# A change to a kernel

A Trainium2 kernel in raw Bass. Each change is traced through the code before it is run; then its result is given, and at the end why.

## The inputs

The reference program's inputs, by name, type and shape:

~~~text
L0_attn_x: float32 [4, 1024, 256]
L0_attn_w_qkv: float32 [768, 256]
L0_attn_w_proj: float32 [256, 256]
L0_attn_b_proj: float32 [256]
L0_attn_q_gamma: float32 [16]
L0_attn_q_beta: float32 [16]
L0_attn_k_gamma: float32 [16]
L0_attn_k_beta: float32 [16]
L0_ffn_w_gate: int32 [768, 256]
L0_ffn_w_up: int32 [768, 256]
L0_ffn_w_down: int32 [256, 768]
L1_attn_w_qkv: float32 [256, 768]
L1_attn_w_out: float32 [256, 256]
L1_attn_head_scales: float32 [8]
L1_ffn_norm_weight: float32 [256]
L1_ffn_router_weight: float32 [16, 256]
L1_ffn_router_bias: float32 [16]
L1_ffn_fc1_weight: float32 [12, 1024, 256]
L1_ffn_fc1_bias: float32 [12, 1024]
L1_ffn_fc2_weight: float32 [12, 256, 1024]
L1_ffn_fc2_bias: float32 [12, 256]
L1_ffn_constant_vectors: float32 [2, 256]
~~~

## The kernel

This version passes the check below. Parts that the changes do not touch are left out, as marked.

~~~python
from contextlib import ExitStack
import numpy as np
import concourse.bass as bass
from concourse import mybir
F32 = mybir.dt.float32
BF16 = mybir.dt.bfloat16
I32 = mybir.dt.int32
U32 = mybir.dt.uint32
ALU = mybir.AluOpType
ACT = mybir.ActivationFunctionType
AX = mybir.AxisListType
P = 128
BATCH, SEQ, DIM = 4, 1024, 256
TOKENS = BATCH * SEQ
TILES = TOKENS // P
TPB = SEQ // P
CD = DIM // P
BLK = 512
TPK = BLK // P
# ... lines 20 to 24 left out
SLOT_COLS = 256 + 4
# ... lines 26 to 38 left out
C_IDENT, C_MASK_Q, C_MASK_K, C_BEFORE, C_COS, C_SIN, C_IOTA, C_DIRS, C_NAMES, C_SPARE = np.cumsum(
# ... lines 40 to 69 left out
    def sb(self, name, shape, dt=F32):
        return self.ctx.enter_context(self.nc.sbuf_tensor(f"{self.phase}_{name}", shape, dt))
# ... lines 72 to 82 left out
    def sb(self, name, shape, dt=F32):
        self.end -= -(-int(np.prod(shape[1:])) * mybir.dt.size(dt) // 32) * 32
        return self.nc.alloc_sbuf_tensor_at(f"{self.phase}_{name}", shape, dt, offset=self.end)
def phase_qkv0(nc, d, keep, stacks, shared):
    with ExitStack() as ctx:
        a = Alloc(nc, ctx, "a")
        const = keep["const"]
# ... lines 90 to 121 left out
        prep = a.sem("prep")
# ... lines 123 to 133 left out
        def _(sp):
# ... lines 135 to 157 left out
            sp.dma_start(const[:], d["constants"]).then_inc(const_in, 16)
# ... lines 159 to 172 left out
        def _(pool):
# ... lines 174 to 178 left out
            def steps(b, lo, hi):
                for k in range(lo, hi):
# ... lines 181 to 186 left out
                    if (not first(b) or m >= 0) and m < TPB:
# ... lines 188 to 192 left out
                        pool.tensor_tensor(out, zs[:, m % 2], tab, ALU.add).then_inc(y_done, 1)
            pipeline(pool, steps, LAG)
        @block.tensor
        def _(pe):
# ... lines 197 to 217 left out
            def turn(b, t):
# ... lines 219 to 290 left out
        def _(dve):
# ... lines 292 to 296 left out
            last.then_inc(prep, 1)
            dve.wait_ge(prep, 1)
            dve.tensor_scalar(wmean[:], wmean[:], 1.0 / D0, None, ALU.mult).then_inc(prep, 1)
            dve.wait_ge(prep, 2)
# ... lines 301 to 306 left out
            dve.tensor_copy(gbs[:, :, half:D0], gb[:, :, 0:half]).then_inc(prep, 1)
            dve.wait_ge(prep, 3)
            for g in (gb, gbs):
                last = dve.tensor_scalar(g[:, 0:2], g[:, 0:2], float(D0) ** -0.5, None, ALU.mult)
            last.then_inc(prep, 1)
            dve.wait_ge(prep, 4)
# ... lines 313 to 315 left out
            for x in range(2):
# ... lines 317 to 319 left out
                dve.tensor_tensor(ropeD[:, :, x], sin, row(gbs, 1), ALU.mult).then_inc(prep, 1)
                dve.tensor_tensor(ropeA[:, :, x], cos, row(gb, 0), ALU.mult)
                dve.tensor_tensor(ropeB[:, :, x], sin, row(gbs, 0), ALU.mult).then_inc(prep, 1)
            dve.wait_ge(prep, 8)
            dve.tensor_tensor(ropeC[:], ropeC[:], ropeD[:], ALU.add).then_inc(rope_made, 1)
            def steps(b, lo, hi):
                for k in range(lo, hi):
                    n = b * TPB + k
                    if k < TPB:
# ... lines 329 to 331 left out
                        dve.tensor_reduce(ss[:, k % 2], sq[:, k % 2].rearrange("p (h c) -> p h c", c=D0), AX.X,
                                          ALU.add).then_inc(red_done, 1)
                    m = k - 1
                    if (not first(b) or m >= 0) and m < TPB:
# ... lines 336 to 339 left out
                        dve.tensor_tensor(zs[:, m % 2], za[:, m % 2], zb[m % 2][:], ALU.add).then_inc(zs_done, 1)
# ... lines 341 to 374 left out
        def sb(name, kb, shape, dt=F32):
            return nc.alloc_sbuf_tensor_at("x_" + name, shape, dt, offset=top + kb * 1024)
# ... lines 377 to 418 left out
class Stacks0:
# ... lines 420 to 425 left out
    def add(self, a, buffers):
# ... lines 427 to 445 left out
def phase_attention0(nc, d, keep, weights, stacks, shared):
    HALVES = SEQ // BLK
    ROUNDS = HALVES * TPB
    UNITS = ROUNDS * G0
# ... lines 450 to 511 left out
    with ExitStack() as ctx:
# ... lines 513 to 605 left out
        def _(pool):
# ... lines 607 to 610 left out
            for i in range(BUFS):
                for r in range(R0):
                    pool.dma_start(kst[i][r * ROWS0 + K:r * ROWS0 + KM].bitcast(F32),
                                   ones[:].to_broadcast([HALVES1, PAIRS0, SEQ])).then_inc(ones_set, 16)
# ... lines 615 to 659 left out
        def _(pe):
# ... lines 661 to 679 left out
            def values(g, R, first, end):
                half, kt = R // TPB, R % TPB
                cols = slice(first * BLK // G0, end * BLK // G0)
                if first == 0:
                    pe.wait_ge(exped, g * UNITS + (R + 1) * G0 + SBANKS)
# ... lines 685 to 692 left out
            def score(g, s):
# ... lines 694 to 701 left out
                if wide(g, s):
# ... lines 703 to 706 left out
                    else:
                        pe.wait_ge(exped, g * UNITS + s - WBANKS + (w < WBANKS) + 1 + SBANKS)
# ... lines 709 to 712 left out
                else:
                    pe.wait_ge(exped, g * UNITS + exps_before(free + 1) + SBANKS)
# ... lines 715 to 723 left out
            def burst(g, k):
                for s in units_of(k):
                    score(g, s)
                for i, at in enumerate(TURN_PLACES):
                    u = HALVES * g + 1 + i
                    if at // SBANKS == k and u < TURNS:
                        pe.wait_ge(exped, g * UNITS + exps_before(at - SBANKS + 1) + SBANKS)
# ... lines 731 to 753 left out
        def _(act):
# ... lines 755 to 768 left out
            def unit(g, s):
                act.wait_ge(scores, g * UNITS + s + 1)
# ... lines 771 to 827 left out
HPS = SEQ // BLK
# ... lines 829 to 839 left out
class Layer0Weights:
# ... lines 841 to 863 left out
    def prepare(self, pool, const, part):
        raw, geo, dot, dot2 = self.raw, self.geo, self.dot, self.dot2
        names = list(self.shapes)
        if part == 0:
            pool.wait_ge(self.w_in, 16 * 6)
            for n in self.WHOLE:
                pool.tensor_scalar(raw[n][:], raw[n][:].bitcast(I32), INT8_SCALE, None, ALU.mult).then_inc(self.scaled, 1)
        if part == 1:
# ... lines 872 to 883 left out
            pool.tensor_tensor(dot2[:], dot[:], geo[:, :, :, 2], ALU.add).then_inc(self.geo_step, 1)
# ... lines 885 to 907 left out
def phase_ffn0(nc, d, keep, weights, shared):
    with ExitStack() as ctx:
        a = Alloc(nc, ctx, "c", weights.alloc)
        const = keep["const"]
# ... lines 912 to 940 left out
        prep, vset = a.sem("prep"), a.sem("vset")
# ... lines 942 to 946 left out
        S = {n: a.sem(n) for n in names}
# ... lines 948 to 996 left out
        def _(pool):
            pool.memset(eps[:], LN_EPS).then_inc(prep, 1)
# ... lines 999 to 1004 left out
            last.then_inc(prep, 1)
            def step(b, h):
                if (now := lagged(b, h, 0)) and not now[2]:
                    n, i, new = now
                    pool.wait_ge(xin_in[i], b * 16 + 16)
                    pool.tensor_tensor(xin[:, i], xin[:, i], bproj[:].unsqueeze(1).to_broadcast([P, TPK, DIM]),
                                       ALU.add).then_inc(shared.biased, 1)
# ... lines 1012 to 1019 left out
        def _(pe):
            def turn(out, src, count):
                for c in range(CD):
                    for t in range(TPK):
                        mm = pe.transpose(out[c][:, t * P:(t + 1) * P], src[:, t, c * P:(c + 1) * P], ident)
                    mm.then_inc(count, 1)
# ... lines 1026 to 1031 left out
            def turn_x2(b, h):
                if now := lagged(b, h, 2):
# ... lines 1034 to 1041 left out
                    turn(TR, x2[:, i], S["x2_turned"])
            def turn_x1(b, h):
                if now := lagged(b, h, 0):
# ... lines 1045 to 1048 left out
                    turn(PG, x1[:, i], S["x1_turned"])
# ... lines 1050 to 1111 left out
        def _(act):
# ... lines 1113 to 1115 left out
            act.wait_ge(prep, 1)
            act.activation(warm[:], eps[:], ACT.Sqrt)
            def deviation(which, i, n, count, done):
                act.wait_ge(S[count], (n + 1) * TPK)
# ... lines 1120 to 1124 left out
            def step(b, h):
# ... lines 1126 to 1141 left out
                if now := lagged(b, h, 2):
                    n, i, new = now
                    act.wait_ge(v_out[i], stored(b, h, 2))
                    if n == 0:
                        act.wait_ge(prep, PREP)
# ... lines 1147 to 1154 left out
                if now := lagged(b, h, 2):
                    n, i, new = now
                    tok = slice(n * BLK, (n + 1) * BLK)
# ... lines 1158 to 1172 left out
        def _(dve):
# ... lines 1174 to 1179 left out
            def moments_of(which, src, n, count, done):
                for t in range(TPK):
                    dve.wait_ge(S[count], n * TPK + t + 1)
# ... lines 1183 to 1207 left out
            def step(b, h):
# ... lines 1209 to 1225 left out
                if now := lagged(b, h, 0):
                    n, i, new = now
                    dve.wait_ge(shared.biased, n + 1)
                    for t in range(TPK):
                        dve.wait_ge(S["projected"], n * TPK + t + 1)
                        dve.tensor_tensor(s1[:, t], xin[:, i, t], PO[t % 2][:, 0:DIM], ALU.add).then_inc(S["summed1"], 1)
# ... lines 1232 to 1245 left out
                for t in range(TPK):
                    if t == TPK // 2 and (other := lagged(b, h, 0)):
                        low_halves(other[0], x1T, [bank[:] for bank in PG], "x1")
                    if now:
                        n, i, new = now
                        dve.wait_ge(S["downed"], n * TPK + t + 1)
                        dve.tensor_tensor(s2[:, t], x1[:, i, t], PO[t % 2][:, 0:DIM], ALU.add).then_inc(S["summed2"], 1)
# ... lines 1253 to 1262 left out
def load_keys1(sp, d, g, q, k, arrived):
    hg, tok = g % HG1, slice(g // HG1 * SEQ, (g // HG1 + 1) * SEQ)
# ... lines 1265 to 1268 left out
def values1(d, b):
    return d["v1"][b * SEQ:(b + 1) * SEQ, :].rearrange("(g p i) c -> g p i c", g=HG1, p=P)
# ... lines 1271 to 1275 left out
TOP_K = 2
SLOTS = E * CAP
SUM_ROWS = TOKENS + CAP
NOWHERE = float(2 * SLOTS)
class Routed:
    def __init__(self, nc, ctx, shared):
        a = Alloc(nc, ctx, "r", shared.alloc)
        self.x3 = a.sb("x3", [P, TILES, DIM])
        self.x3_out, self.last_x3_out = a.sem("x3_out"), a.sem("last_x3_out")
        self.sums_in = [a.sem(f"sums_in{n}") for n in range(BLOCKS)]
    def store(self, eng, d, n, out):
        eng.dma_start(d["sums1"][n * BLK:(n + 1) * BLK, :].rearrange("(t p) c -> p t c", p=P),
                      self.x3[:, n * TPK:(n + 1) * TPK]).then_inc(out, 16)
    def load_sums(self, sp, d, n):
        sp.dma_start(self.x3[:, n * TPK:(n + 1) * TPK].rearrange("p t c -> p (t c)"),
                     d["sums1"][n * BLK:(n + 1) * BLK, :].rearrange("(p t) c -> p (t c)", p=P)).then_inc(self.sums_in[n], 16)
class Routing:
    UNITS = [(0, TPB), (TPB, TPB), (2 * TPB, TPB), (3 * TPB, TPK), (3 * TPB + TPK, TPK)]
# ... lines 1294 to 1297 left out
    SPREAD, SPREAD_FROM = 6, BATCH * HPS - HPS
    PROJECT = (10, 14)
    STATS = (11, 15)
    AGGR = (16, 17)
    VARIANCE, ROOTS, DEVIATION = 18, 20, 21
    NORM = 22
    TURN = (24, 26)
    SEND_COPY = 24
    LOGITS = (27, 28, 29, 30)
    CHOICE = LOGITS[-1]
# ... lines 1308 to 1319 stand in the diff
        a = Alloc(nc, ctx, "e", shared.alloc)
        self.tokens, self.PM, self.max_taken, self.entry = tokens, PM, max_taken, entry
        self.iota = const[:, C_IOTA:C_IOTA + E]
        self.sums = [weights.w1[:, p].rearrange("p i (c n) -> p i c n", n=BLK) for p in range(2)]
        self.shares = [weights.w2[:, p].rearrange("p (i c h) n -> p i c (h n)", i=HPS, c=CD) for p in range(2)]
        self.x3T = self.shares
        self.x2 = a.sb("x2", [P, HPS, TPK, DIM])
# ... lines 1327 to 1330 left out
        self.wrn = a.sb("wrn", [P, CD, E])
        self.br = a.sb("br", [P, E])
        self.nw = a.sb("nw", [P, DIM])
        self.before = a.sb("before", [P, P], BF16)
        self.ones = a.sb("ones", [P, P], BF16)
        self.heads = a.sb("heads", [P, P])
# ... lines 1337 to 1343 stand in the diff
        self.roots = a.sb("roots", [P, 2, TPB])
        self.rroots = a.sb("rroots", [P, 2, TPB])
        self.scaled, self.logits, self.below, self.expd, self.prob = (
            a.sb(n, [P, TPB, E]) for n in ("scaled", "logits", "below", "expd", "prob"))
        self.top, self.total, self.rtotal, self.wsum, self.divisor, self.rwsum = (
            a.sb(n, [P, TPB]) for n in ("top", "total", "rtotal", "wsum", "divisor", "rwsum"))
        self.best = a.sb("best", [P, TPB, 8])
        self.besti = a.sb("besti", [P, TPB, 8], U32)
        self.onehot, self.ranked = (a.sb(n, [P, TPB, TOP_K, E]) for n in ("onehot", "ranked"))
        self.expert, self.rank, self.kept, self.slot, self.place, self.holds, self.moves, self.target, self.weight = (
            a.sb(n, [P, TPB, TOP_K]) for n in ("expert", "rank", "kept", "slot", "place", "holds", "moves", "target", "weight"))
        self.to_slot = a.sb("to_slot", [P, TPB, TOP_K], I32)
        self.scan = [a.sb(f"scan{i}", [P, 2 * self.LEAD + TPB + TPK, E], BF16) for i in range(4)]
        self.carry = a.sb("carry", [P, 2, E], BF16)
        self.sums_in = [a.sem(f"sums_in{i}") for i in range(HPS)]
        self.shares_in = [a.sem(f"shares_in{i}") for i in range(HPS)]
        self.x2_in = [a.sem(f"x2_in{i}") for i in range(HPS)]
        self.totals_in = [a.sem(f"totals_in{i}") for i in range(HPS)]
        self.totals_made = [a.sem(f"totals_made{i}") for i in range(HPS)]
        self.shares_out = [a.sem(f"shares_out{i}") for i in range(HPS)]
        self.spread_made, self.spread_done = a.sem("spread_made"), a.sem("spread_done")
        self.w_in, self.prep, self.seen, self.pool_seen = (a.sem(n) for n in ("w_in", "prep", "seen", "pool_seen"))
        self.var_step = [a.sem(f"var_step{i}") for i in range(2)]
        self.step = [a.sem(f"step{i}") for i in range(2)]
        (self.weighed, self.projected, self.stat, self.aggr, self.rooted, self.unrooted, self.shifted, self.x3_done,
         self.x3_turned, self.logits_ready, self.expd_done, self.counted, self.ranks_ready, self.routed,
         self.xn_done, self.scattered) = (
            a.sem(n) for n in ("weighed", "projected", "stat", "aggr", "rooted", "unrooted", "shifted", "x3_done",
                               "x3_turned", "logits_ready", "expd_done", "counted", "ranks_ready", "routed",
                               "xn_done", "scattered"))
# ... lines 1374 to 1378 left out
    @classmethod
    def at(cls, T, last):
        found = [(u, T - origin) for u, origin in enumerate(cls.ORIGINS) if 0 <= T - origin < cls.TICKS]
        return found + [(len(cls.ORIGINS), k) for k in last.get(T - cls.ORIGINS[-1], ())]
    @classmethod
    def blocks(cls, u):
        first, count = cls.UNITS[u]
        return range(first // TPK, (first + count) // TPK)
    @classmethod
    def block_at(cls, u, k, ticks):
        if k in ticks and ticks.index(k) < len(cls.blocks(u)):
            return cls.blocks(u)[ticks.index(k)]
    @classmethod
    def tiles_at(cls, u, k, first):
        start, count = cls.UNITS[u]
        return range(start + 2 * (k - first), start + 2 * (k - first) + 2) if first <= k < first + count // 2 else ()
    @classmethod
    def parts(cls, u):
        return cls.LOGITS if cls.UNITS[u][1] == TPB else cls.LOGITS[-1:]
    @classmethod
    def part_at(cls, u, k):
        if k in cls.parts(u):
            i, share = cls.parts(u).index(k), cls.UNITS[u][1] // len(cls.parts(u))
            return i, range(i * share, (i + 1) * share), cls.parts_through(u - 1) + i + 1
    @classmethod
    def parts_through(cls, u):
        return sum(len(cls.parts(i)) for i in range(u + 1))
    @classmethod
    def entries(cls, u, k):
        found = []
        for name, ticks in (("project", cls.PROJECT), ("turn", cls.TURN)):
            n = cls.block_at(u, k, ticks)
            if n is not None:
                found.append((name, n))
        if part := cls.part_at(u, k):
            found.append(("logits", u, part[0]))
        if k == cls.SPREAD and cls.blocks(u)[0] >= cls.SPREAD_FROM:
            found.append(("spread", cls.blocks(u)[0]))
# ... lines 1417 to 1422 stand in the diff
        return self.bank("ranks", u)[:, 0, 0:self.UNITS[u][1] * E]
    def free(self, eng, *name):
        n = self.entry[name]
        eng.wait_ge(self.max_taken[n % 2], n // 2 + 1)
    def taken(self, eng, *name):
        n = self.entry[name]
# ... lines 1429 to 1438 left out
    def send_sums(self, sp, outT, g, half):
# ... lines 1440 to 1442 left out
        for j in range(G1):
            rows = slice(j * P // G1, (j + 1) * P // G1)
# ... lines 1445 to 1451 left out
    def store_shares(self, sp, d, g, half):
        sp.wait_ge(self.totals_made[half], g + 1)
        b, hg = g // HG1, g % HG1
        heads, tok = slice(hg * G1, (hg + 1) * G1), slice(b * SEQ + half * BLK, b * SEQ + (half + 1) * BLK)
        sp.dma_start(d["shares1"][heads, tok].rearrange("h (c n) -> h c n", n=self.CUTS), self.totals[:, half])\
          .then_inc(self.shares_out[half], 16)
    def load_shares(self, sp, d, g, half):
# ... lines 1459 to 1462 left out
        heads, tok = slice(hg * G1, (hg + 1) * G1), slice(b * SEQ + half * BLK, b * SEQ + (half + 1) * BLK)
        share = d["shares1"][heads, tok].unsqueeze(1).to_broadcast([G1, D1, BLK])
        to = hg * G1 * D1
        sp.dma_start(self.shares[b % 2][to % P:to % P + G1 * D1, half, to // P], share).then_inc(self.shares_in[half], 16)
    def load_tokens(self, pool, d, b):
        if b > 0:
            pool.wait_ge(self.x3_done, b * TPB)
        for i in range(HPS):
            tok = slice(b * SEQ + i * BLK, b * SEQ + (i + 1) * BLK)
# ... lines 1472 to 1475 left out
    def wait_shares_free(self, sp, b):
        sp.wait_ge(self.logits_ready, self.parts_through(b if b + 1 < BATCH else len(self.UNITS) - 1))
    def fill(self, pe, ident, spare, *name):
        for i in range(self.FILLS.get(name, 0)):
            pe.matmul(spare[:, 0:P], ident, ident, start=True, stop=True)
    def multiply(self, pe, ident, spare, u, k):
        start, count = self.UNITS[u]
        b = start // TPB
        n = self.blocks(u)[0]
        if k == self.SPREAD and n >= self.SPREAD_FROM:
# ... lines 1486 to 1490 left out
        if n is not None:
            self.fill(pe, ident, spare, "project", n)
            out = self.bank("project", n)
            if n == 0:
                pe.wait_ge(self.prep, self.PREP)
            pe.wait_ge(self.weighed, (n + 1) * CD)
            self.free(pe, "project", n)
# ... lines 1498 to 1504 left out
        if n is not None:
            self.fill(pe, ident, spare, "turn", n)
            out = self.bank("turn", n)
            pe.wait_ge(self.x3_done, (n + 1) * TPK)
            self.free(pe, "turn", n)
            for c in range(CD):
                for t in range(TPK):
                    mm = pe.transpose(out[:, c, t * P:(t + 1) * P], self.tokens.x3[:, n * TPK + t, c * P:(c + 1) * P], ident)
            mm.then_inc(self.x3_turned, 1)
        if part := self.part_at(u, k):
            name = ("logits", u, part[0])
            self.fill(pe, ident, spare, *name)
            out = self.bank(*name)
            for n in self.blocks(u):
                self.taken(pe, "turn", n)
# ... lines 1520 to 1526 left out
        if k == self.RANKS:
# ... lines 1528 to 1530 left out
            pe.matmul(out, self.before[:], self.scan[0][:, lead:lead + count].rearrange("p t e -> p (t e)"),
                      start=True, stop=False)
            pe.matmul(out, self.ones[:], self.scan[3][:, lead - 1:lead - 1 + count].rearrange("p t e -> p (t e)"),
                      start=False, stop=False)
            pe.matmul(out, self.ones[:], self.carry[:, u % 2].unsqueeze(1).to_broadcast([P, count, E]), start=False, stop=True)\
              .then_inc(self.ranks_ready, 1)
    def activate(self, act, u, k):
        start, count = self.UNITS[u]
        b, lo = start // TPB, start % TPB
        us = slice(lo, lo + count)
        if k == self.ROOTS:
            if u == 0:
                act.wait_ge(self.prep, self.PREP)
            act.wait_ge(self.var_step[u % 2], u // 2 * 3 + 3)
            act.activation(self.roots[:, 0, us], self.moments[:, us, 1], ACT.Sqrt, bias=self.eps[:, 0:1])
            act.activation(self.roots[:, 1, us], self.meansq[:, us], ACT.Sqrt, bias=self.eps[:, 0:1]).then_inc(self.rooted, 1)
        for tile in self.tiles_at(u, k, self.NORM):
            t = tile % TPB
            act.wait_ge(self.shifted, u + 1)
            act.activation(self.tokens.x3[:, tile], self.x2[:, t // TPK, t % TPK], ACT.Identity,
                           bias=self.shift[:, t:t + 1], scale=self.rroots[:, 0, t:t + 1]).then_inc(self.x3_done, 1)
        n = self.block_at(u, k, self.TURN)
        if n is not None:
            act.wait_ge(self.x3_turned, n + 1)
            act.activation(self.x3T[b % 2][:, n % HPS], self.bank("turn", n)[:], ACT.Copy)\
               .then_inc(self.max_taken[self.entry["turn", n] % 2], 1)
        if k == self.EXPS:
            act.wait_ge(self.step[u % 2], u // 2 * self.STEPS + 3)
            act.activation(self.expd[:, us], self.below[:, us], ACT.Exp).then_inc(self.expd_done, 1)
# ... lines 1560 to 1564 left out
        if half > 0:
            dve.wait_ge(self.spread_done, half)
        shape = list(self.spread.shape)
        dve.tensor_tensor(self.spread[:], self.diagonal[:].unsqueeze(2).to_broadcast(shape),
                          self.totals[:, half].unsqueeze(1).to_broadcast(shape), ALU.mult).then_inc(self.spread_made, 1)
    def choose(self, dve, u, k):
        start, count = self.UNITS[u]
# ... lines 1572 to 1577 stand in the diff
            dve.wait_ge(step, u // 2 * self.STEPS + n)
        for c in range(CD):
            n = self.block_at(u, k - c, self.WEIGH_LAST if u == len(self.UNITS) - 1 else self.WEIGH)
            if n is not None:
                i = n % HPS
                if c == 0:
                    dve.wait_ge(self.sums_in[i], self.SUM_DMAS * HG1 * (b + 1))
                    dve.wait_ge(self.shares_in[i], 16 * (HG1 * (b + 1) - (b == BATCH - 1)))
                sums, shares = self.sums[b % 2][:, i, c], self.shares[b % 2][:, i, c]
                if n >= self.SPREAD_FROM and c == CD - 1:
                    last, others = slice(P - G1 * D1, P), slice(0, P - G1 * D1)
# ... lines 1589 to 1593 left out
        for i, first in enumerate(self.STATS[:len(self.blocks(u))]):
            if first <= k < first + 2:
                n = self.blocks(u)[i]
                if k == first:
                    self.taken(dve, "project", n)
# ... lines 1599 to 1601 left out
        if n is not None:
# ... lines 1603 to 1605 left out
            dve.tensor_tensor(x2, x2, self.bank("project", n)[:], ALU.add)\
               .then_inc(self.max_taken[self.entry["project", n] % 2], 1)
# ... lines 1608 to 1613 left out
        if k == self.VARIANCE:
            dve.wait_ge(self.aggr, start + count)
            dve.tensor_scalar(self.vareps[:, us], self.moments[:, us, 1], LN_EPS, None, ALU.add).then_inc(var_step, 1)
            dve.wait_ge(var_step, u // 2 * 3 + 1)
            dve.reciprocal(self.rvar[:, us], self.vareps[:, us]).then_inc(var_step, 1)
        if k == self.VARIANCE + 1:
            dve.wait_ge(var_step, u // 2 * 3 + 2)
            dve.tensor_tensor(self.meansq[:, us], self.moments[:, us, 1], self.rvar[:, us], ALU.mult).then_inc(var_step, 1)
        if k == self.DEVIATION:
            if u == 0:
                dve.wait_ge(self.prep, self.PREP)
            dve.wait_ge(self.rooted, u + 1)
            dve.reciprocal(self.rroots[:, :, us], self.roots[:, :, us]).then_inc(self.unrooted, 1)
            dve.wait_ge(self.unrooted, u + 1)
# ... lines 1628 to 1641 stand in the diff
            i, ts, through = part
            dve.wait_ge(self.logits_ready, through)
            these = slice(lo + ts[0], lo + ts[-1] + 1)
            dve.tensor_tensor(self.scaled[:, these],
                              self.bank("logits", u, i)[:, 0, ts[0] * E:(ts[-1] + 1) * E].rearrange("p (t e) -> p t e", e=E),
                              self.rroots[:, 1, these].unsqueeze(2).to_broadcast([P, len(ts), E]), ALU.mult)\
               .then_inc(self.max_taken[self.entry["logits", u, i] % 2], 1)
        if k == self.CHOICE + 1:
            for i in range(len(self.parts(u))):
                self.taken(dve, "logits", u, i)
            dve.tensor_tensor(self.logits[:, us], self.scaled[:, us], self.br[:].unsqueeze(1).to_broadcast([P, count, E]), ALU.add)\
               .then_inc(step, 1)
            past(1)
            dve.tensor_reduce(self.top[:, us], self.logits[:, us], AX.X, ALU.max).then_inc(step, 1)
        if k == self.CHOICE + 2:
            past(2)
            dve.tensor_tensor(self.below[:, us], self.logits[:, us], tiles(self.top[:, us]), ALU.subtract).then_inc(step, 1)
        if k == self.EXPS + 1:
            dve.wait_ge(self.expd_done, u + 1)
            dve.tensor_reduce(self.total[:, us], self.expd[:, us], AX.X, ALU.add).then_inc(step, 1)
            past(4)
            dve.reciprocal(self.rtotal[:, us], self.total[:, us]).then_inc(step, 1)
            past(5)
            dve.tensor_tensor(self.prob[:, us], self.expd[:, us], tiles(self.rtotal[:, us]), ALU.mult).then_inc(step, 1)
            past(6)
            dve.sem_inc(self.seen, 1)
        for tile in self.tiles_at(u, k, self.CHOICE + 5):
            t = tile % TPB
            best = dve.max(self.best[:, t], self.prob[:, t])
            if tile == start + count - 1:
# ... lines 1672 to 1674 left out
        if k == self.CHOICE + 8:
            for t in range(lo, lo + count // 2):
                dve.max_index(self.besti[:, t], self.best[:, t], self.prob[:, t])
        if k == self.CHOICE + 9:
            for t in range(lo + count // 2, lo + count):
# ... lines 1680 to 1682 left out
            dve.tensor_copy(self.expert[:, us], self.besti[:, us, 0:TOP_K]).then_inc(step, 1)
        flat = [P, count * TOP_K, E]
        lead = self.SCAN_AT[u]
        if k == self.CHOICE + 10:
            past(9)
            dve.tensor_tensor(self.onehot[:, us].rearrange("p t k e -> p (t k) e"),
                              self.iota.unsqueeze(1).to_broadcast(flat),
                              self.expert[:, us].rearrange("p t k -> p (t k)").unsqueeze(2).to_broadcast(flat), ALU.is_equal)
            dve.tensor_scalar(self.holds[:, us], self.expert[:, us], float(E_COPY), None, ALU.is_ge).then_inc(step, 1)
            past(10)
            dve.tensor_tensor(self.scan[0][:, lead:lead + count], self.onehot[:, us, 0], self.onehot[:, us, 1], ALU.add)\
               .then_inc(step, 1)
        if k == self.CHOICE + 11:
            for i in range(3):
                past(11 + i)
                ahead = lead - (1 << i)
                dve.tensor_tensor(self.scan[i + 1][:, lead:lead + count], self.scan[i][:, lead:lead + count],
                                  self.scan[i][:, ahead:ahead + count], ALU.add).then_inc(step, 1)
            past(14)
            dve.tensor_tensor(self.carry[:, (u + 1) % 2], self.carry[:, u % 2], self.scan[3][:, lead + count - 1], ALU.add)\
               .then_inc(self.counted, 1)
        if k == self.RANKS:
            dve.wait_ge(self.ranks_ready, u + 1)
            ranks = self.ranks_bank(u).rearrange("p (t e) -> p t e", e=E)
            dve.tensor_tensor(self.ranked[:, us, 0], self.onehot[:, us, 0], ranks, ALU.mult)
            dve.tensor_tensor(self.ranked[:, us, 1], self.onehot[:, us, 1], ranks, ALU.mult)\
               .then_inc(self.max_taken[self.entry["ranks", u] % 2], 1)
        if k == self.RANKS + 1:
            self.taken(dve, "ranks", u)
            dve.tensor_reduce(self.rank[:, us], self.ranked[:, us], AX.X, ALU.add).then_inc(step, 1)
            past(15)
            dve.tensor_scalar(self.kept[:, us], self.rank[:, us], float(CAP), None, ALU.is_lt)
            dve.tensor_scalar(self.place[:, us], self.rank[:, us], float(CAP - 1), None, ALU.min).then_inc(step, 1)
        if k == self.RANKS + 2:
            past(16)
            dve.scalar_tensor_tensor(out=self.slot[:, us], in0=self.expert[:, us], scalar=float(CAP), in1=self.place[:, us],
                                     op0=ALU.mult, op1=ALU.add)
            dve.tensor_tensor(self.moves[:, us], self.holds[:, us], self.kept[:, us], ALU.mult)
# ... lines 1721 to 1727 stand in the diff
            dve.scalar_tensor_tensor(out=self.divisor[:, us], in0=self.wsum[:, us], scalar=0.0, in1=self.wsum[:, us],
                                     op0=ALU.is_le, op1=ALU.add).then_inc(step, 1)
# ... lines 1730 to 1737 stand in the diff
        pool.memset(self.ones[:], 1.0)
        pool.memset(self.eps[:], LN_EPS)
        pool.memset(self.carry[:], 0.0)
        for i in range(4):
            last = pool.memset(self.scan[i][:], 0.0)
        last.then_inc(self.prep, 1)
        for j in range(G1):
            pool.wait_ge(self.prep, 1 + 2 * j)
            rows = slice(j * P // G1, (j + 1) * P // G1)
            first = P - (G1 - j) * D1
            pool.memset(self.heads[rows, first:first + D1], 1.0).then_inc(self.prep, 1)
# ... lines 1749 to 1768 stand in the diff
class ExpertWeights:
    def __init__(self, nc, ctx, shared):
        a = Alloc(nc, ctx, "w", shared.alloc)
        self.w1 = a.sb("w1", [P, 2, CD, FFN])
        self.w2 = a.sb("w2", [P, 2, FC, DIM])
        self.b1 = a.sb("b1", [P, 2, FC])
# ... lines 1775 to 1785 left out
def experts(nc, ctx, d, keep, weights, tokens, shared, banks):
# ... lines 1787 to 1791 left out
    ident = keep["const"][:, C_IDENT:C_IDENT + P]
# ... lines 1793 to 1795 left out
    plain = over.sb("plain", [P, PLAIN, ST, SLOT_COLS])
# ... lines 1797 to 1799 left out
    plain_to = over.sb("plain_to", [P, PLAIN, ST], I32)
    share, far = over.sb("share", [P, 2, ST]), over.sb("far", [P, ST])
    coef = over.sb("coef", [P, 2, ST])
    to = over.sb("to", [P, 2, ST], I32)
# ... lines 1804 to 1806 left out
    x = over.sb("x", [P, 2, ST, SLOT_COLS])
# ... lines 1808 to 1814 left out
    LAST = MLPS - 1
# ... lines 1816 to 1820 left out
    sums = tokens.x3
# ... lines 1822 to 1830 left out
    plain_in, plain_step, plain_ready, plain_scaled, name_step, to_ready, y_scaled, y_free, pool_seen, sent = (
        a.sem(n) for n in ("plain_in", "plain_step", "plain_ready", "plain_scaled", "name_step", "to_ready", "y_scaled",
                           "y_free", "pool_seen", "sent"))
# ... lines 1834 to 1849 left out
    def pair(n):
        return slice(n * PAIR, (n + 1) * PAIR)
    def sync(sp):
# ... lines 1853 to 1874 left out
        sp.wait_ge(sent, ALL_ADDS)
        for n in range(BLOCKS):
            if n == BLOCKS // 2:
                sp.wait_ge(gathered, 16 * ST)
            tokens.load_sums(sp, d, n)
# ... lines 1880 to 1886 left out
    def tensor(pe):
        def turn(s, i):
# ... lines 1889 to 1896 left out
        def up(s, i):
# ... lines 1898 to 1900 left out
            for f in range(FC):
                if not (is_first(s, i) and f < 4):
                    pe.wait_ge(h_cut, n * FC + f - 3)
                at = slice(f * P, (f + 1) * P)
# ... lines 1905 to 1909 left out
        def down(n, i, new):
            pe.wait_ge(w2_done, n + 1)
            for t in range(ST):
                if not (new and t < 2):
                    pe.wait_ge(y_done, n * ST + t - 1)
                at = slice(t * P, (t + 1) * P)
# ... lines 1916 to 1924 left out
        def body(s, i):
            turn(s, i)
# ... lines 1927 to 1937 left out
    def scalar(act):
# ... lines 1939 to 1965 left out
        act.activation(warm[:], keep["const"][:, 0:1], ACT.Gelu)
        over_experts(act, body)
        act.wait_ge(sent, ALL_ADDS)
# ... lines 1969 to 1986 left out
    def gpsimd(pool):
        pool.sem_inc(y_free, 2)
        def add(src, index):
            pool.indirect_dma_start(out=d["sums1"], out_offset=bass.IndirectOffsetOnAxis(ap=index.bitcast(U32), axis=0),
                                    in_=src, in_offset=None, bounds_check=SUM_ROWS - 1, oob_is_err=True,
                                    compute_op=ALU.add).then_inc(sent, 16)
        def add_plain(n):
# ... lines 1994 to 1996 left out
            add(plain[:, e, t, 0:DIM], plain_to[:, e, t:t + 1])
        assert PLAIN * ST == LAST + 1
        pool.wait_ge(tokens.x3_out, 16 * (BLOCKS - HPS))
        pool.wait_ge(tokens.last_x3_out, 16 * HPS)
        for n in range(LAST):
            i = n % 2
            if n > 0:
                pool.wait_ge(sent, 16 * (n * (ST + 1) + 1))
                add_plain(n + 1)
                pool.wait_ge(sent, 16 * (n * (ST + 1) + 2))
            pool.wait_ge(to_ready, n + 1)
            for t in range(ST):
                pool.wait_ge(y_scaled, n * ST + t + 1)
                pool.sem_inc(pool_seen, 1)
                add(y[:, i, t], to[:, i, t:t + 1])
            pool.wait_ge(sent, 16 * (n + 1) * (ST + 1) + (16 if n > 0 else -16))
# ... lines 2013 to 2017 left out
        for t in range(ST):
            pool.indirect_dma_start(out=rows[:, t, 0:DIM], out_offset=None, in_=d["sums1"][0:TOKENS, :],
                                    in_offset=bass.IndirectOffsetOnAxis(ap=to[:, LAST % 2, t:t + 1].bitcast(U32), axis=0),
                                    bounds_check=TOKENS - 1, oob_is_err=False).then_inc(gathered, 16)
        pool.wait_ge(gathered, 16 * ST)
        for t in range(ST):
            pool.wait_ge(bias_scaled, t + 1)
            pool.tensor_tensor(rows[:, t, 0:DIM], rows[:, t, 0:DIM], bias[:, t, 0:DIM], ALU.add).then_inc(based, 1)
        for n in range(PAIRS):
            pool.wait_ge(rstd_done, n + 1)
            for t in range(n * PAIR, (n + 1) * PAIR):
                if not act_tile(t):
                    pool.tensor_scalar(sums[:, t], sums[:, t], rstd[:, t:t + 1], shift[:, t:t + 1], ALU.mult, ALU.add)\
                        .then_inc(pool_normed, 1)
        pool.wait_ge(out_done, 16 * BLOCKS)
        for t in range(ST):
            pool.wait_ge(last_normed, t + 1)
            pool.sem_inc(pool_seen, 1)
            pool.indirect_dma_start(out=d["out"], out_offset=bass.IndirectOffsetOnAxis(
                ap=to[:, LAST % 2, t:t + 1].bitcast(U32), axis=0), in_=y[:, LAST % 2, t], in_offset=None,
# ... lines 2038 to 2043 left out
    def vector(dve):
# ... lines 2045 to 2052 left out
        def destinations(rows, expert, share, far, coef, to, step, steps_before, ready):
            dve.scalar_tensor_tensor(out=far, in0=rows[:, :, DIM], scalar=0.0, in1=spare, op0=ALU.is_le, op1=ALU.mult)
            dve.scalar_tensor_tensor(out=share[:, 0], in0=rows[:, :, DIM + 1], scalar=expert, in1=rows[:, :, DIM + 2],
                                     op0=ALU.is_equal, op1=ALU.mult)
            dve.scalar_tensor_tensor(out=share[:, 1], in0=rows[:, :, DIM + 1], scalar=expert, in1=rows[:, :, DIM + 3],
                                     op0=ALU.not_equal, op1=ALU.mult).then_inc(step, 1)
            dve.wait_ge(step, steps_before + 1)
            dve.scalar_tensor_tensor(out=to, in0=rows[:, :, DIM], scalar=-1.0, in1=far, op0=ALU.add, op1=ALU.add)
            dve.tensor_tensor(coef, share[:, 0], share[:, 1], ALU.add).then_inc(ready, 1)
        spare = keep["const"][:, C_SPARE:C_SPARE + ST]
        def numbers(n):
            return keep["const"][:, bass.ds(C_IOTA + E_MLP + n if isinstance(n, int) else dve.snap(n + (C_IOTA + E_MLP)), 1)]
        def plain_destinations():
            dve.wait_ge(plain_in, 16 * (PLAIN + E_MLP - E_CONST))
            for e in range(PLAIN):
                destinations(plain[:, e], float(E_COPY + e), plain_share[:, e], plain_far[:, e], plain_coef[:, e],
                             plain_to[:, e], plain_step, e, plain_ready)
        def measure(t):
            if t % TPK == 0:
                dve.wait_ge(tokens.sums_in[t // TPK], 16)
# ... lines 2073 to 2087 left out
        def last_sums(t):
# ... lines 2089 to 2093 left out
            dve.scalar_tensor_tensor(out=y[:, i, t], in0=PY[t % 2][:], scalar=coef[:, i, t:t + 1], in1=rows[:, t, 0:DIM],
                                     op0=ALU.mult, op1=ALU.add).then_inc(y_done, 1)
# ... lines 2096 to 2107 left out
        def add_bias(n, i, t):
# ... lines 2109 to 2111 left out
            dve.tensor_tensor(y[:, i, t], b2[:, i], PY[t % 2][:], ALU.add).then_inc(y_done, 1)
# ... lines 2113 to 2155 left out
def phase_layer1(nc, d, keep, weights, tokens, shared):
# ... lines 2157 to 2164 left out
    STEPS, ROUNDS = len(STEP_LIST), len(ROUND_LIST)
    UNITS = ROUNDS * G1
# ... lines 2167 to 2203 left out
    with ExitStack() as ctx:
        a = Alloc(nc, ctx, "d", shared.alloc)
        const = keep["const"]
# ... lines 2207 to 2242 left out
        def _(sp):
# ... lines 2244 to 2290 left out
            sp.wait_ge(route.scattered, 16 * TOP_K * TILES)
            experts_sp(sp)
        @block.tensor
        def _(pe):
# ... lines 2295 to 2313 left out
            def values(g, r):
# ... lines 2315 to 2320 left out
                else:
                    pe.wait_ge(exped, g * UNITS + (r + 1) * G1 + SBANKS)
# ... lines 2323 to 2329 left out
            def slot(g, i):
# ... lines 2331 to 2338 left out
                for j in range(G1):
# ... lines 2340 to 2342 left out
                    else:
                        pe.wait_ge(exped, g * UNITS + exps_before(place(s) - SBANKS + 1) + SBANKS)
# ... lines 2345 to 2348 left out
                if i == TURN and left:
                    pe.wait_ge(exped, g * UNITS + exps_before(TURN_PLACE - SBANKS + 1) + SBANKS)
# ... lines 2351 to 2380 left out
        def _(pool):
# ... lines 2382 to 2385 left out
            def mask(g, i):
                if DIAGONAL[i]:
                    for s in range(i * G1, (i + 1) * G1):
                        pool.wait_ge(exped, g * UNITS + s + 1 + SBANKS)
# ... lines 2390 to 2410 left out
        def _(act):
# ... lines 2412 to 2422 left out
            def unit(g, s):
                w = queries(*ROUND_LIST[s // G1])[1]
                act.wait_ge(scores, g * UNITS + s + 1)
# ... lines 2426 to 2495 left out
def program(nc, d):
# ... lines 2497 to 2500 left out
    with ExitStack() as ctx:
        keep = {"const": ctx.enter_context(nc.sbuf_tensor("const", [P, C_COLS], F32))}
# ... lines 2503 to 2510 left out
        with ExitStack() as layer1:
            weights = ExpertWeights(nc, layer1, shared)
            tokens = Routed(nc, layer1, shared)
# ... lines 2514 to 2558 left out
~~~

## The check

Each version is built for the chip and then run in the instruction-level simulator with its race detector on. The run must end, and the outputs must be finite and agree with the reference within bounds. A version can fail by a data race, a semaphore race, a deadlock, NaN or inf, wrong values, a read of memory that it has not written, or a refusal by the build. The simulator fills memory that was never written with NaN and refuses most reads of bytes that still belong to an earlier tile.

## Change 1, to the kernel above

~~~diff
--- before.py
+++ after.py
@@ -1308,12 +1308,12 @@
     EXPS, RANKS = 33, 43
     SCATTER = 47
     BEHIND = SCATTER - SEND_COPY
-    LAST_PE = {10: (SPREAD,), 11: (10,), 31: (24,), 32: (CHOICE,), RANKS + 1: (RANKS,)}
+    LAST_PE = {10: (SPREAD,), 11: (10,), 31: (24,), RANKS: (CHOICE,), RANKS + 1: (RANKS,)}
     LAST_ACT = {24: (20,), 25: (22,), 26: (23,), 33: (24,), EXPS + BEHIND: (EXPS,)}
     LAST_DVE = {12: (1, 2), 23: (10, 11, 12, 16, 18, 19), 24: (21,)}
     LAST_DVE.update(zip(range(SCATTER, SCATTER + BEHIND), zip(range(SEND_COPY, SCATTER))))
     LAST_POOL = dict(zip(range(SCATTER + BEHIND, SCATTER + BEHIND + 2 * TPK), zip(range(SCATTER, SCATTER + 2 * TPK))))
-    FILLS = {("project", 7): 15, ("logits", 3, 0): 5, ("turn", 7): 8, ("logits", 4, 0): 5}
+    FILLS = {("project", 7): 15, ("logits", 3, 0): 5, ("logits", 4, 0): 5}
     LEAD = TPB // 2
     SCAN_AT = [LEAD, LEAD, LEAD, LEAD, 2 * LEAD + TPB]
     def __init__(self, nc, ctx, const, weights, tokens, shared, PM, max_taken, entry):
@@ -1337,7 +1337,7 @@
         self.diagonal = a.sb("diagonal", [P, P // G1])
         self.spread = a.sb("spread", [P, P // G1, G1 * BLK // P])
         self.eps = a.sb("eps", [P, 1])
-        self.xn = a.sb("xn", [P, TPB, SLOT_COLS])
+        self.xn = a.sb("xn", [P, TPB + TPK, SLOT_COLS])
         self.stats = a.sb("stats", [P, TPB, 6])
         self.moments = a.sb("moments", [P, TPB, 2])
         self.vareps, self.rvar, self.meansq, self.shift = (a.sb(n, [P, TPB]) for n in ("vareps", "rvar", "meansq", "shift"))
@@ -1417,6 +1417,10 @@
         if k == cls.RANKS:
             found.append(("ranks", u))
         return found
+    @classmethod
+    def sent_at(cls, u):
+        start, count = cls.UNITS[u]
+        return {len(cls.UNITS) - 2: TPB, len(cls.UNITS) - 1: 0}.get(u, start % TPB)
     def bank(self, *name):
         return self.PM[self.entry[name] % 2]
     def ranks_bank(self, u):
@@ -1572,6 +1576,8 @@
         b, lo = start // TPB, start % TPB
         us = slice(lo, lo + count)
         step, var_step = self.step[u % 2], self.var_step[u % 2]
+        sent = self.sent_at(u)
+        xs = slice(sent, sent + count)
         def tiles(row):
             return row.unsqueeze(2).to_broadcast([P, count, E])
         def past(n):
@@ -1628,14 +1634,14 @@
             dve.scalar_tensor_tensor(out=self.shift[:, us], in0=self.moments[:, us, 0], scalar=-1.0, in1=self.rroots[:, 0, us],
                                      op0=ALU.mult, op1=ALU.mult).then_inc(self.shifted, 1)
         if k == self.SEND_COPY:
-            if b > 0:
+            if 0 < u < len(self.UNITS) - 2:
                 dve.wait_ge(self.scattered, 16 * TOP_K * TPB * b)
-            name = self.xn[:, us, DIM]
-            dve.tensor_scalar(name, name, float(SEQ), None, ALU.add)
+            name = self.xn[:, xs, DIM]
+            dve.tensor_scalar(name, name, float(SEQ * (b + 1) if sent >= TPB else SEQ + (lo - sent) * P), None, ALU.add)
         for tile in self.tiles_at(u, k, self.SEND_COPY):
             t = tile % TPB
             dve.wait_ge(self.x3_done, tile + 1)
-            dve.scalar_tensor_tensor(out=self.xn[:, t, 0:DIM], in0=self.tokens.x3[:, tile],
+            dve.scalar_tensor_tensor(out=self.xn[:, sent + t - lo, 0:DIM], in0=self.tokens.x3[:, tile],
                                      scalar=self.rroots[:, 1, t:t + 1], in1=self.nw[:], op0=ALU.mult, op1=ALU.mult)\
                .then_inc(self.xn_done, 1)
         if part := self.part_at(u, k):
@@ -1721,7 +1727,7 @@
             dve.tensor_tensor(self.weight[:, us], self.best[:, us, 0:TOP_K], self.kept[:, us], ALU.mult).then_inc(step, 1)
             past(17)
             dve.tensor_scalar(self.target[:, us], self.moves[:, us], -NOWHERE, NOWHERE, ALU.mult, ALU.add)
-            dve.tensor_copy(self.xn[:, us, DIM + 1], self.expert[:, us, 0])
+            dve.tensor_copy(self.xn[:, xs, DIM + 1], self.expert[:, us, 0])
             dve.tensor_tensor(self.wsum[:, us], self.weight[:, us, 0], self.weight[:, us, 1], ALU.add).then_inc(step, 1)
             past(18)
             dve.tensor_tensor(self.to_slot[:, us], self.target[:, us], self.slot[:, us], ALU.add)
@@ -1730,8 +1736,10 @@
         if k == self.RANKS + 3:
             past(19)
             dve.reciprocal(self.rwsum[:, us], self.divisor[:, us]).then_inc(step, 1)
+            if u == len(self.UNITS) - 2:
+                dve.wait_ge(self.scattered, 16 * TOP_K * TPB * b)
             past(20)
-            dve.tensor_tensor(self.xn[:, us, DIM + 2:DIM + 2 + TOP_K], self.weight[:, us],
+            dve.tensor_tensor(self.xn[:, xs, DIM + 2:DIM + 2 + TOP_K], self.weight[:, us],
                               self.rwsum[:, us].unsqueeze(2).to_broadcast([P, count, TOP_K]), ALU.mult).then_inc(self.routed, 1)
     def prepare(self, pool, const):
         pool.memset(self.heads[:], 0.0)
@@ -1749,20 +1757,22 @@
             pool.wait_ge(self.prep, 2 + 2 * j)
             pool.tensor_copy(self.diagonal[rows], const[rows, C_IDENT + rows.start:C_IDENT + rows.stop]).then_inc(self.prep, 1)
         pool.wait_ge(self.prep, 1 + 2 * G1)
-        pool.tensor_copy(self.xn[:, :, DIM], const[:, C_NAMES:C_NAMES + TPB]).then_inc(self.prep, 1)
+        pool.tensor_copy(self.xn[:, 0:TPB, DIM], const[:, C_NAMES:C_NAMES + TPB])
+        pool.tensor_copy(self.xn[:, TPB:TPB + TPK, DIM], const[:, C_NAMES:C_NAMES + TPK]).then_inc(self.prep, 1)
         pool.tensor_copy(self.before[:], const[:, C_BEFORE:C_BEFORE + P]).then_inc(self.prep, 1)
         pool.wait_ge(self.w_in, self.W_DMAS)
         pool.tensor_tensor(self.wrn[:], self.wr[:], self.nwc[:].to_broadcast([P, CD, E]), ALU.mult).then_inc(self.prep, 1)
     def send(self, pool, d, u, k):
         start, count = self.UNITS[u]
         if self.SCATTER <= k < self.SCATTER + count * TOP_K:
-            t, c = (start + (k - self.SCATTER) // TOP_K) % TPB, (k - self.SCATTER) % TOP_K
+            i, c = (k - self.SCATTER) // TOP_K, (k - self.SCATTER) % TOP_K
+            t, x = start % TPB + i, self.sent_at(u) + i
             if k == self.SCATTER:
                 pool.wait_ge(self.routed, u + 1)
                 pool.wait_ge(self.xn_done, start + count)
                 pool.sem_inc(self.pool_seen, 1)
             pool.indirect_dma_start(out=d["slots"], out_offset=bass.IndirectOffsetOnAxis(
-                ap=self.to_slot[:, t, c:c + 1].bitcast(U32), axis=0), in_=self.xn[:, t], in_offset=None,
+                ap=self.to_slot[:, t, c:c + 1].bitcast(U32), axis=0), in_=self.xn[:, x], in_offset=None,
                 bounds_check=SLOTS - 1, oob_is_err=False).then_inc(self.scattered, 16)
 FFN = 1024
 FC = FFN // P
~~~

### Trace

**Step 1. The hunks, in order.**
- `LAST_PE`: entry `32: (CHOICE,)` becomes `RANKS: (CHOICE,)`. PE issues the last unit's logits at relative tick 43. This touches the `PM` banks through `entry`, plus `max_taken` and `logits_ready`.
- `FILLS`: the key `("turn", 7)` goes, so eight dummy matmuls into `spare` go.
- `xn` grows from 8 to 12 rows of `SLOT_COLS` (260) fp32.
- New `sent_at(u)`.
- `choose`: new `sent`, `xs`.
- `SEND_COPY`: the `scattered` wait now covers units 1 and 2 only; the name rows and the added constant change; the `xn` destination row changes.
- `RANKS + 2`: the expert name is written to `xs`.
- `RANKS + 3`: a `scattered` wait is added for unit 3; shares go to `xs`.
- `prepare`: the name copy is split in two.
- `send`: separate indices `t` for `to_slot` and `x` for `xn`.

**Step 2. Tick order of the last unit.** `UNITS` gives (0,8), (8,8), (16,8), (24,4), (28,4). `at` places unit `len(cls.ORIGINS)` through `last.get(T - cls.ORIGINS[-1])`. `LAST_DVE` with `SCATTER` 47 and `BEHIND` 23 maps keys 47..69 to k = 24..46, so unit 4 runs k=24 at 47, k=30 at 53 and k=43 at 66. This fits four origins with unit 4 hung on unit 3's origin. The `ORIGINS` line itself is left out. In each tick the ordinary units precede the last one.

**Step 3. New PE order: can it deadlock?** The old late order was logits 3 at 30, turn 7 at 31, logits 4 at 32, ranks 3 at 43, ranks 4 at 44. The new order is logits 3, turn 7, then at tick 43 ranks 3 followed by logits 4, then ranks 4 at 44. Logits 4 now queues behind ranks 3. Ranks 3 needs unit 3's scans, which DVE finishes at k=41 from logits 3, already issued. Nothing in unit 3 up to there needs logits 4. Logits 4 needs `taken(pe, "turn", 7)`, which ACT gives at key 33. ACT first does unit 3's `EXPS` there, which needs DVE's k=32 of unit 3. Ranks 4 needs DVE's unit 4 k=41 at key 64, which needs logits 4 read at key 53. Every edge points backwards, with no cycle.

**Step 4. Banks.** Number logits 3 as a. Then turn 7 is a+1, ranks 3 a+2, logits 4 a+3, ranks 4 a+4, if `entry` is built from the same table; that construction is left out. Logits 4 takes turn 7's bank, freed by the ACT copy. Ranks 4 takes ranks 3's bank, freed by `.then_inc(self.max_taken[self.entry["ranks", u] % 2], 1)` at DVE tick 43. While DVE reads ranks 3, PE writes logits 4 in the other `PM`, so there is no bank collision of the kind the Trainium skill's PSUM page warns about. Each bank's next entry is gated by `free`, so its increments come in one order.

**Step 5. Other users of logits 4.** `wait_shares_free` for b=3 waits for `parts_through(4)`, so the load over `x3T` still follows the later logits matmul; it merely starts later. DVE's wait `through` for unit 4 still counts parts in the order 3, 4. The names `RANKS` and `CHOICE` exist: `EXPS, RANKS = 33, 43` and `CHOICE = LOGITS[-1]` precede the table. `FILLS.get(name, 0)` tolerates the missing key.

**Step 6. Row map.** `sent_at` gives 0, 0, 0, 8, 0. Unit 0 writes rows 0..7. Unit 3 writes `sent + t - lo`: t = 0..3 gives 8..11, the last of 12. Unit 4: t = 4..7 gives 0..3. In `send`, unit 4's first trip has i=0, t=4, x=0; the last has k-47=7, i=3, c=1, t=7, x=3. Unit 1 at k-47=9 gives i=4, t=4, x=4. `to_slot` keeps index t, where DVE writes it through `us`. The writes through `xs` keep count rows, as those through `us` had.

**Step 7. Names.** Let row r start at N + r·128. Units 0, 1 and 2 add 1024 each to rows 0..7. Previously batch 3 would reach N + 4·1024 + t·128.
- Unit 3: rows 8..11 start from `C_NAMES[0:4]` and gain `SEQ * (b + 1)` = 4096, giving N + 4096 + t·128, as needed.
- Unit 4: rows 0..3 stand at N + 3072 + r·128 and gain 1024 + (4-0)·128, giving N + 4096 + (r+4)·128, tokens of tiles 28..31.

Both agree; the other units still add 1024.

**Step 8. Who writes rows 8..11 first?** The names come from the second `pool.tensor_copy`, which carries the one `prep` increment; the count is unchanged, so `PREP` still fits. Does that increment cover the first copy? The Trainium skill's TensorE page says that GPSIMD is per-Q7 strict FIFO, and its GPSIMD page that completion needs writes landed on all eight cores. Both copies use the same partition split, so each core's first copy precedes its second. DVE waits for `PREP` in unit 0's `DEVIATION`, before any `SEND_COPY`. Columns 0..255, DIM+1 and DIM+2..3 of rows 8..11 are written by unit 3 before `routed` reaches 4. The scatter's 260 columns are all covered.

**Step 9. Removed waits: can a scatter still be reading?** Unit 3 overwrites rows no scatter has used. Unit 4 overwrites rows 0..3, read by unit 2's DMAs. Unit 3's k=46 now holds `dve.wait_ge(self.scattered, 16 * TOP_K * TPB * b)` = 16·2·8·3 = 768, exactly the 48 DMAs of units 0..2. Unit 4's k=24 is at tick 47, one later on the same in-order queue, so its first write follows the wait.

**Step 10. Is 768 unambiguous?** DMA completion is not FIFO, so unit 3's increments must not fill the count. Unit 3's scatter needs `routed` at 4, and that increment follows the wait on DVE. So no unit 3 DMA exists before 768 is met by units 0..2. Units 1 and 2 wait for 256 and 512 ahead of their own `routed`, likewise. This explains why the wait stands before the share write.

**Step 11. Does the added wait hang?** Unit 2's scatters need `routed` 3 and `xn_done` 24. DVE has already issued both: `routed` is incremented in unit order on one queue. The old code asked for the same 768 earlier, at unit 3's k=24. `past(19)` and `past(20)` counts do not move, since a wait adds no step. `xn_done` for unit 3 asks for 28 and unit 4's increments come after.

**Step 12. Space.** `xn` grows by 4·260·4 = 4160 bytes per partition. The total cannot be formed, because many allocations are left out, and the layout of `over` is not printed. Nothing printed shows an overflow.

**Step 13. Weighing.** No printed line yields a fault. The riskiest new access is unit 4's name update and copies into rows 0..3, closed by the 768 wait at unit 3's `RANKS + 3` with `LAST_DVE` placing k=24 at tick 47. What remains is the unseen space total and the unseen building of `entry`. The forecast is that the version passes.

Verdict before the run: it passes the check (chance of passing: 85 in 100).

### Result

The version failed with a data race.

~~~text
RaceCondition: Single-core race (core 0)
WRITE(e_to_slot) without proper synchronization with prior op READ(e_to_slot) that updates e_scattered to 528, but this WRITE only waited on e_scattered >= 512.
Prior Instruction I-22260 :  PL DMACopy out=[dt.float32@slots_set:[[260, 8192], [1, 260]]] in=[dt.float32@e_xn_set:[[3120, 128], [1, 260]], dt.uint32@e_to_slot_set:[[16, 128], [1, 1]], R[Pool_val_8191_22258]] queue=qPoolDynamic mode=Copy oob_is_err=False cce_op=AluOpType.bypass single_packet=False ant_dge_precooked=False  update:S[e_scattered]+=16
Current Instruction I-25540 : DVE TensorTensor wait:S[e_step1]>=38 out=[dt.int32@e_to_slot_set:[[16, 128], [1, 8]]] in=[dt.float32@e_target_set:[[16, 128], [1, 8]], dt.float32@e_slot_set:[[16, 128], [1, 8]]] op=AluOpType.add 
~~~

## Trying a fix

The message sets a DVE write of eight `to_slot` elements, waiting on `e_step1` >= 38, against a Pool scatter that reads `to_slot` and raises `e_scattered` to 528. The write is likely unit 3's at `RANKS + 2` after `past(18)`, with 20 steps per unit on `step[1]`. The read is unit 2's first scatter, 512 + 16. Unit 3 gets new `xn` rows, but `to_slot` still uses `us`, rows 0..3. The changed condition at `SEND_COPY` leaves unit 3 without its 768 wait there, and the replacement at `RANKS + 3` comes after this write, so only unit 2's wait for 512 precedes it. A repair can put 768 before the write. Moving the added wait up to `RANKS + 2` does so, keeps the `SEND_COPY` relief, and still protects unit 4.

~~~diff
--- before.py
+++ after.py
@@ -1730,4 +1730,6 @@
             dve.tensor_copy(self.xn[:, xs, DIM + 1], self.expert[:, us, 0])
             dve.tensor_tensor(self.wsum[:, us], self.weight[:, us, 0], self.weight[:, us, 1], ALU.add).then_inc(step, 1)
+            if u == len(self.UNITS) - 2:
+                dve.wait_ge(self.scattered, 16 * TOP_K * TPB * b)
             past(18)
             dve.tensor_tensor(self.to_slot[:, us], self.target[:, us], self.slot[:, us], ALU.add)
@@ -1737,6 +1739,4 @@
             past(19)
             dve.reciprocal(self.rwsum[:, us], self.divisor[:, us]).then_inc(step, 1)
-            if u == len(self.UNITS) - 2:
-                dve.wait_ge(self.scattered, 16 * TOP_K * TPB * b)
             past(20)
             dve.tensor_tensor(self.xn[:, xs, DIM + 2:DIM + 2 + TOP_K], self.weight[:, us],
~~~

All 48 scatters of units 0..2 now complete before unit 3 writes `to_slot`. Unit 4's writes to rows 4..7 and its `xn` rows 0..3 follow on the same DVE queue. Unit 3's scatters still need `routed` 4, incremented after the wait, so 768 stays unambiguous. The original kernel waited for 768 even earlier, so a deadlock is unlikely, and step counts and space are unchanged. A second race hidden by the first, around the later logits 4, is the main remaining risk. Chance of passing: 91 in 100.

The patched version passed the check.

The run confirms that waiting for 768 before the `to_slot` write removes the reported race, and it showed no further fault; the patched version was not run on a chip. The patch cures the fault. The wait now stands one tick earlier than in change 1, still far later than in the kernel before it. Rows of its own in `to_slot` would be another place to mend. The 20 steps per unit rest on `STEPS`, which is left out.

## Why change 1 failed

A compute engine's write to bytes that an asynchronous DMA reads has to be ordered after that read, here by a wait for the DMA's completion, and this holds for the index operand of a scatter as for its data. In the kernel before the change, `if b > 0` at `SEND_COPY` made unit 3 wait for all the scatters of units 0..2, and that one wait guarded both `xn` and `to_slot`.

A chip may be exposed too: the Trainium skill's DMA page gives the completion semaphore as the ordering available, and nothing printed orders this pair. An index overwritten before it is read could send a row to a wrong slot, or drop it where the new value lies past `bounds_check`. Not run.

The trace in hindsight. Step 9 went wrong. It asked whether a scatter can still be reading and closed unit 3 with "Unit 3 overwrites rows no scatter has used". That holds for `xn` only. Step 6 came close: "`to_slot` keeps index t, where DVE writes it through `us`" matched writer to reader within one unit and did not ask which unit last used those rows.

The printed code showed it: `to_slot` has `TPB` rows, unit 3 has `start % TPB` = 0, and the write at `RANKS + 2` precedes the wait at `RANKS + 3`. Step 10's remark that the wait stands before the share write because of the count drew a reason from placement without testing what else precedes it. Its count of 768 holds, and the patched version relies on it. Step 13's "No printed line yields a fault" was false, and it named unit 4's `xn` rows as the riskiest access.

To carry over. When a wait for DMA completion is moved later because one source buffer got fresh rows, list every operand those DMAs read, the index tensor of an indirect DMA included, and check that each one's next write is still ordered after those reads, by this wait or by another that covers the same DMAs.
